# A change to a kernel

A Trainium2 kernel in Tile. Each change is traced through the code before it is run; then its result is given, and at the end why.

## The inputs

From the reference program:

~~~python
kernel_name = 'mk_recurrent_d2_jaxref_r8_4ca49e'
~~~

The reference program's inputs, by name, type and shape:

~~~text
L0_attn_x: float32 [2, 1024, 256]
L0_attn_W_Q: float32 [256, 256]
L0_attn_W_K: float32 [128, 256]
L0_attn_W_V: float32 [128, 256]
L0_attn_W_O: float32 [256, 256]
L0_ffn_lut: float32 [16]
L0_ffn_gate_idx: int32 [688, 256]
L0_ffn_up_idx: int32 [688, 256]
L0_ffn_down_idx: int32 [256, 688]
L1_attn_Wx: float32 [256, 256]
L1_attn_Ww: float32 [256, 256]
L1_attn_bw: float32 [256]
L1_attn_Wk: float32 [256, 256]
L1_attn_Wv: float32 [256, 256]
L1_attn_Wr: float32 [256, 256]
L1_attn_Wout: float32 [256, 256]
L1_attn_gamma: float32 [256]
L1_attn_beta: float32 [256]
L1_ffn_gate_w: float32 [8, 256]
L1_ffn_expert_gate: float32 [8, 176, 256]
L1_ffn_expert_up: float32 [8, 176, 256]
L1_ffn_expert_down: float32 [8, 256, 176]
L1_ffn_shared_gate: float32 [352, 256]
L1_ffn_shared_up: float32 [352, 256]
L1_ffn_shared_down: float32 [256, 352]
~~~

## The kernel

This version passes the check below. Parts that the changes do not touch are left out, as marked.

~~~python
import math
from contextlib import ExitStack
import numpy as np
import concourse.bass as bass
import concourse.tile as tile
from concourse import mybir
from concourse.bass import ts
from concourse._compat import with_exitstack
F32 = mybir.dt.float32
I32 = mybir.dt.int32
AF = mybir.ActivationFunctionType
ALU = mybir.AluOpType
AX = mybir.AxisListType
P = 128
B = 2
S = 1024
NT = B * S
NTC = NT // P
CPB = S // P
E = 256
KC = E // P
NBLK = NT // 512
BC = 512 // P
EPS = 1e-5
HD = 16
KV = 8
SLOT = 32
NQT = 4
HS = 24
INTER = 688
LUT = 16
F0 = [(i * P, min(P, INTER - i * P)) for i in range((INTER + P - 1) // P)]
NF0 = len(F0)
WLUT = 2 * KC * INTER + NF0 * E
NLEV = 7
NE = 8
EI = 176
EXP_CH = NE * EI
SH_CH = 2 * EI
MOE_CH = EXP_CH + SH_CH
F1 = [(i * P, min(P, MOE_CH - i * P)) for i in range((MOE_CH + P - 1) // P)]
NF1 = len(F1)
NFE = EXP_CH // P
C_ID, C_SEL, C_LEV, C_ST = 0, P, 2 * P, 2 * P + 8 * P
C_PRIO = C_ST + P
C_ALL = C_PRIO + NE
def attention(nc, tc, xs, xnT, s_sb, wlut, ident, epst, wqkv_d, rope_d, lut_d, idx_d, wo_d):
    with ExitStack() as st:
        att = st.enter_context(tc.tile_pool(name="att", bufs=1))
        att2 = st.enter_context(tc.tile_pool(name="att2", bufs=2))
        psum = bass.MemoryType.PSUM
        one = st.enter_context(tc.tile_pool(name="one", bufs=3, space=psum))
        two = st.enter_context(tc.tile_pool(name="two", bufs=2, space=psum))
        ctxp = st.enter_context(tc.tile_pool(name="ctxp", bufs=1, space=psum))
        st.enter_context(tc.manual_schedule())
        def bank(name):
            return one.tile([P, 512], F32, tag="one", name=name)
        wqkv = att.tile([P, KC, 512], F32, name="wqkv")
        nc.scalar.dma_start(wqkv, wqkv_d)
        rope = att.tile([P, 2, CPB, 8], F32, name="rope")
        nc.scalar.dma_start(rope, rope_d)
        lut = att.tile([P, LUT], F32, name="lut")
        nc.gpsimd.dma_start(lut, lut_d)
        wo = att.tile([P, KC, E], F32, name="wo")
        nc.gpsimd.dma_start(wo, wo_d)
        knat = []
        for k in range(4):
            kn = att.tile([P, KV, SLOT], F32, name=f"knat{k}")
# ... lines 69 to 72 left out
        for b in range(B):
            qns.append(att.tile([P, NQT, CPB, 4, SLOT], F32, name=f"qn{b}"))
            kTs.append(att.tile([P, 2, S], F32, name=f"kT{b}"))
        vpad = att.tile([P, NTC, KV, SLOT], F32, name="vpad")
# ... lines 77 to 83 left out
        def stats(b):
            mv = att.tile([P, CPB, 2], F32, name=f"mv_a{b}")
            for c in range(CPB):
                bst = att2.tile([P, 6], F32, tag="bst", name=f"bst_a{b}_{c}", bufs=4)
                nc.vector.bn_stats(bst, xs[:, b * CPB + c, :])
                nc.vector.bn_aggr(mv[:, c, :], bst)
            rstd = att.tile([P, CPB], F32, name=f"rstd_a{b}")
            nc.scalar.activation(rstd, mv[:, :, 1], AF.Sqrt, bias=epst)
            nc.vector.reciprocal(rstd, rstd)
            mvs.append(mv)
            rstds.append(rstd)
        xns, rots = {}, {}
        def norm(b, c):
            t = b * CPB + c
            xn = att2.tile([P, E], F32, tag="xn", name=f"xn0_{t}", bufs=4)
            nc.vector.tensor_scalar(
                xn, xs[:, t, :], mvs[b][:, c, 0:1], rstds[b][:, c : c + 1], ALU.subtract, ALU.mult
            )
            xns[t] = xn
        def turn_x(b, c):
            t = b * CPB + c
            ps = bank(f"xnTp_{t}")
            for kc in range(KC):
                for k in range(2):
                    nc.tensor.transpose(
                        ps[:, (2 * kc + k) * P : (2 * kc + k + 1) * P], xns[t + k][:, ts(kc, P)], ident
                    )
            nc.scalar.copy(
                xnT[:, :, t * P : (t + 2) * P], ps.rearrange("p (k s) -> p k s", k=KC)
            )
        def qkv(b, c):
# ... lines 115 to 121 left out
            cs = att2.tile([P, 2, HS, 8], F32, tag="cs", name=f"cs_{t}", bufs=1)
            sn = att2.tile([P, 2, HS, 8], F32, tag="sn", name=f"sn_{t}", bufs=1)
# ... lines 124 to 138 left out
                def heads(a):
                    return a if dst is kn else a.rearrange("p (t i) d -> p t i d", i=4)
# ... lines 141 to 146 left out
        def turn_k(b, c):
            pk = bank(f"kTp_{b}_{c}")
            pkv = pk.rearrange("p (j k s) -> p j k s", j=2, k=2)
            for j in range(2):
                for k in range(2):
                    nc.tensor.transpose(
                        pkv[:, j, k, :], knat[(c + k) % 4][:, ts(j, 4), :], ident
                    )
            nc.scalar.copy(
                kTs[b][:, :, c * P : (c + 2) * P], pk.rearrange("p (j s) -> p j s", j=2)
            )
        LSTEP = WLUT // 8
        codes = {}
        def decode(piece, j):
            at = slice(piece * LSTEP, (piece + 1) * LSTEP)
            if j == 0:
                codes[piece] = att2.tile([P, LSTEP], I32, tag="idx", name=f"idx_{piece}")
                nc.sync.dma_start(codes[piece], idx_d[:, at])
            dst = wlut[:, at]
            if j:
                dst = att2.tile([P, LSTEP], F32, tag="pick", name=f"pick_{piece}_{j}")
# ... lines 168 to 172 left out
        GROUPS = B * NQT
        UNITS = 16 * GROUPS
        qTs, tops, es, cxs, cts, ctxs = {}, {}, {}, {}, {}, {}
        def turn_q(g, h, tag):
            b, T = divmod(g, NQT)
            ps = bank(f"{tag}p_{g}_{h}")
            for c in range(BC):
                nc.tensor.transpose(ps[:, ts(c, P)], qns[b][:, T, BC * h + c], ident)
            qT = att2.tile([P, 512], F32, tag=tag, name=f"{tag}_{g}_{h}")
            nc.scalar.copy(qT, ps)
            qTs[tag, g, h] = qT
        def largest(n, pair):
# ... lines 185 to 187 left out
            if half == 0 and pair == 0:
                tops[g, c] = att2.tile([P, 2, 4], F32, tag="top", name=f"top_{g}_{c}", bufs=4)
            ps = two.tile([P, 2, 512], F32, tag="two", name=f"mx_{n}_{pair}")
# ... lines 191 to 209 left out
        def weigh(n, i):
            g, u = divmod(n, 16)
            b, T = divmod(g, NQT)
            h, c = divmod(u, 8)
            at = slice(SLOT * i, SLOT * (i + 1))
            ps = bank(f"sc_{n}_{i}")
            nc.tensor.matmul(
                ps, kTs[b][at, T // 2, ts(c, P)], qTs["qTb", g, h][at, :], start=True, stop=True
            )
            e = att2.tile([P, 512], F32, tag="e", name=f"e_{n}_{i}", bufs=13)
            nc.scalar.activation(e, ps, AF.Exp, scale=1.0 / math.sqrt(E))
            es[n, i] = e
        def gather(n):
# ... lines 223 to 227 left out
            if c == 0:
                cxs[g, h] = ctxp.tile([P, 512], F32, tag="cx", name=f"cx_{g}_{h}")
# ... lines 230 to 237 left out
            if c == CPB - 1:
                ct = att2.tile([P, 512], F32, tag="ct", name=f"ct_{g}_{h}", bufs=1)
                nc.scalar.copy(ct, cxs.pop((g, h)))
                cts[g, h] = ct
        def divide(g, h):
            b, T = divmod(g, NQT)
            if b not in ctxs:
                ctxs[b] = att.tile([P, CPB, E], F32, tag="ctx", name=f"ctx_{b}")
# ... lines 246 to 250 left out
            rd = att2.tile([P, BC, 4, 1], F32, tag="rd", name=f"rd_{g}_{h}")
# ... lines 252 to 258 left out
        def project(b, c):
# ... lines 260 to 263 left out
            cT = att2.tile([P, KC, P], F32, tag="cT", name=f"cT_{t}")
# ... lines 265 to 271 left out
        AHEAD = 12
# ... lines 273 to 302 left out
        for n in range(0, UNITS + 2, 2):
            on = n < UNITS
            a, m = n, n + AHEAD
            ahead = m < UNITS
            def top(k, pair):
                if ahead:
                    largest(m + k, pair)
            def wt(k, i):
                if on:
                    weigh(a + k, i)
# ... lines 313 to 370 left out
):
    nc = tc.nc
    pers = ctx.enter_context(tc.tile_pool(name="pers", bufs=1))
    def bank2(name):
        return big.tile([P, 2, 512], F32, tag="big", name=name)
    def bank1(name):
        return acc.tile([P, 512], F32, tag="acc", name=name)
    xs = pers.tile([P, NTC, E], F32, name="xs")
    x_v = x_d.rearrange("(c p) e -> p c e", p=P)
    for n in range(NBLK):
        nc.sync.dma_start(xs[:, ts(n, BC), :], x_v[:, ts(n, BC), :])
    cst = pers.tile([P, C_ALL], F32, name="cst")
    nc.gpsimd.dma_start(cst, cst_d)
    ident = cst[:, C_ID : C_ID + P]
    densel = cst[:, C_SEL : C_SEL + P]
    levels = cst[:, C_LEV : C_LEV + 8 * P]
    after = cst[:, C_ST : C_ST + P]
    prio = cst[:, C_PRIO : C_PRIO + NE]
    epst = pers.tile([P, 1], F32, name="epst")
    nc.vector.memset(epst, EPS)
    onet = pers.tile([P, 1], F32, name="onet")
    nc.vector.memset(onet, 1.0)
    xnT = pers.tile([P, KC, NT], F32, name="xnT")
    s_sb = pers.tile([P, NTC, E], F32, name="s_sb")
    small = ctx.enter_context(tc.tile_pool(name="small", bufs=2))
    def row_stats(mv, src, name):
        st = small.tile([P, 6], F32, tag="bst", name=f"bst_{name}", bufs=4)
        nc.vector.bn_stats(st, src)
        nc.vector.bn_aggr(mv, st)
    def inv_std(mv, n, name):
        sd = small.tile([P, NTC], F32, tag="sd", name=f"sd_{name}")
        nc.scalar.activation(sd[:, :n], mv[:, :n, 1], AF.Sqrt, bias=epst)
        rstd = small.tile([P, NTC], F32, tag="rstd", name=f"rstd_{name}")
        nc.vector.reciprocal(rstd[:, :n], sd[:, :n])
        return rstd
    def norm_stats(rows, name):
        mv = small.tile([P, NTC, 2], F32, tag="mv", name=f"mv_{name}")
        for k, src in enumerate(rows):
            row_stats(mv[:, k, :], src, f"{name}_{k}")
        return mv, inv_std(mv, len(rows), name)
    def normalize(out, src, mv, rstd, k):
        nc.vector.tensor_scalar(
            out, src, mv[:, k, 0:1], rstd[:, k : k + 1], ALU.subtract, ALU.mult
        )
    def transpose_block(srcs, name):
        ps = bank2(name)
        for kc in range(KC):
            for k, s in enumerate(srcs):
                nc.tensor.transpose(ps[:, kc, ts(k, P)], s[:, ts(kc, P)], ident)
        return ps
    with tc.tile_pool(name="ffw", bufs=1) as ffw:
        wlut = ffw.tile([P, WLUT], F32, name="wlut")
# ... lines 423 to 428 left out
        big = ctx.enter_context(tc.tile_pool(name="big", bufs=3, space=bass.MemoryType.PSUM))
        acc = ctx.enter_context(tc.tile_pool(name="acc", bufs=2, space=bass.MemoryType.PSUM))
        with tc.tile_pool(name="ff0", bufs=2) as ff0:
            for n in range(NBLK):
                hT = ff0.tile([P, NF0, 512], F32, tag="hT", name=f"h0_{n}")
                for f, (lo, sz) in enumerate(F0):
# ... lines 435 to 444 left out
                    sg = ff0.tile([P, 512], F32, tag="sg", name=f"sg0_{n}_{f}")
                    nc.scalar.activation(sg[:sz], ps[:sz, 0, :], AF.Silu)
                    nc.vector.tensor_tensor(hT[:sz, f, :], sg[:sz], ps[:sz, 1, :], ALU.mult)
                for k in range(BC):
# ... lines 449 to 458 left out
                    g = ff0.tile([P, E], F32, tag="g", name=f"g0_{t}")
                    nc.scalar.activation(g, po[:, 0:E], AF.Silu)
                    sgt = ff0.tile([P, E], F32, tag="sgt", name=f"sgt0_{t}")
                    nc.gpsimd.tensor_tensor(sgt, s_sb[:, t, :], g, ALU.mult)
                    nc.gpsimd.tensor_tensor(xs[:, t, :], xs[:, t, :], sgt, ALU.add)
    moe = ctx.enter_context(tc.tile_pool(name="moe", bufs=1))
    wg1 = moe.tile([P, KC, MOE_CH], F32, name="wg1")
    wu1 = moe.tile([P, KC, MOE_CH], F32, name="wu1")
    esel = moe.tile([NE, EXP_CH], F32, name="esel")
    comb = moe.tile([P, NTC, NE], F32, name="comb")
    with tc.tile_pool(name="rec", bufs=1) as rec, tc.tile_pool(name="rec2", bufs=2) as rec2:
        gate = rec.tile([P, KC, NE], F32, name="gate")
        nc.sync.dma_start(gate, gate_d)
        gb = rec.tile([P, 2, KC], F32, name="gb")
        nc.sync.dma_start(gb, gb_d)
        w1 = rec.tile([P, KC, 6, E], F32, name="w1")
        nc.sync.dma_start(w1, w1_d)
        bw = rec.tile([P, E], F32, name="bw")
        nc.sync.dma_start(bw, bw_d)
        msk = rec.tile([P, NLEV, P], I32, name="msk")
        nc.sync.dma_start(msk, msk_d)
        nc.sync.dma_start(wg1, wg_d)
        nc.sync.dma_start(wu1, wu_d)
        nc.sync.dma_start(esel, esel_d)
        def normed(t, name):
            xn = rec2.tile([P, E], F32, tag="xn", name=name, bufs=4)
            normalize(xn, xs[:, t, :], mva, ra, t)
            return xn
        mva, ra = norm_stats([xs[:, t, :] for t in range(NTC)], "b")
        mvb = small.tile([P, NTC, 2], F32, tag="mvb", name="mvb", bufs=1)
# ... lines 489 to 506 left out
        RS = [P, NTC, NE]
        def wide(ap):
            return ap.unsqueeze(2).to_broadcast(RS)
        def rt(name, shape=RS):
            return rec.tile(shape, F32, name=name)
        prow = prio.unsqueeze(1).to_broadcast(RS)
        lg, mx, sm, pr = rt("lg"), rt("mx", [P, NTC]), rt("sm", [P, NTC]), rt("pr")
# ... lines 514 to 523 left out
        for k in range(2):
# ... lines 525 to 530 left out
            if k == 0:
                nc.vector.scalar_tensor_tensor(left, hot, -2.0, pr, ALU.mult, ALU.add)
                src = left
            tops.append(m)
            hots.append(hot)
        den = rt("den", [P, NTC])
        nc.vector.tensor_tensor(den, tops[0], tops[1], ALU.add)
        nc.vector.tensor_scalar(den, den, 1e-20, None, ALU.add)
        nc.vector.reciprocal(den, den)
        nc.vector.tensor_tensor(hots[0], hots[0], hots[1], ALU.add)
        nc.vector.tensor_tensor(pr, pr, hots[0], ALU.mult)
        nc.vector.tensor_tensor(comb, pr, wide(den), ALU.mult)
        def block(n):
            rows, tcs = [], list(range(n * BC, (n + 1) * BC))
            for t in tcs:
                xn = normed(t, f"xn1b_{t}")
                x2 = rec2.tile([P, E], F32, tag="x2", name=f"x2_{t}", bufs=4)
                normalize(x2, xn, mvb, rb, t)
                rows.append(x2)
            ps = transpose_block(rows, f"x2Tp_{n}")
            x2T = rec.tile([P, KC, 512], F32, tag="x2T", name=f"x2T_{n}")
            for kc in range(KC):
                nc.vector.tensor_scalar(
                    x2T[:, kc, :],
                    ps[:, kc, :],
                    gb[:, 0, kc : kc + 1],
                    gb[:, 1, kc : kc + 1],
                    ALU.mult,
                    ALU.add,
                )
            def project_T(which, name):
                pp = bank2(name)
                for m in range(KC):
                    for kc in range(KC):
                        nc.tensor.matmul(
                            pp[:, m, :],
                            w1[:, kc, which, ts(m, P)],
                            x2T[:, kc, :],
                            start=(kc == 0),
                            stop=(kc == KC - 1),
                        )
                return pp
            wxT = rec.tile([P, KC, 512], F32, tag="tmp", name=f"wxT_{n}")
            nc.vector.tensor_copy(wxT, project_T(0, f"wxp_{n}"))
            rT = rec2.tile([P, KC, 512], F32, tag="rT", name=f"rT_{n}")
            nc.scalar.activation(rT, project_T(1, f"rp_{n}"), AF.Sigmoid)
            kT = rec2.tile([P, KC, 512], F32, tag="kT1", name=f"kT1_{n}")
            nc.vector.tensor_copy(kT, project_T(2, f"kp_{n}"))
            kv = rec2.tile([P, BC, 2 * E], F32, tag="kv", name=f"kv_{n}")
            z = rec2.tile([P, BC, E], F32, tag="z", name=f"z_{n}")
            for k, t in enumerate(tcs):
                pp = bank2(f"kvz_{t}")
                for kc in range(KC):
                    nc.tensor.matmul(
                        pp[:, 0, :],
                        x2T[:, kc, ts(k, P)],
                        w1[:, kc, 2:4, :],
                        start=(kc == 0),
                        stop=(kc == KC - 1),
                    )
                for kc in range(KC):
                    nc.tensor.matmul(
                        pp[:, 1, 0:E],
                        wxT[:, kc, ts(k, P)],
                        w1[:, kc, 4, :],
                        start=(kc == 0),
                        stop=(kc == KC - 1),
                    )
                nc.scalar.copy(kv[:, k, :], pp[:, 0, :])
                nc.vector.tensor_tensor(z[:, k, :], pp[:, 1, 0:E], bw, ALU.add)
            az = rec.tile([P, BC, E], F32, tag="tmp", name=f"az_{n}")
            nc.vector.scalar_tensor_tensor(az, z, -1.0, z, ALU.mult, ALU.max)
            nc.scalar.activation(az, az, AF.Exp, scale=-1.0)
            nc.scalar.activation(az, az, AF.Ln, bias=onet)
            nc.vector.scalar_tensor_tensor(z, z, 0.0, az, ALU.max, ALU.add)
            return rT, kT, kv, z
        st, blocks = [], {}
        for b in range(B):
            s = rec.tile([P, 2, P], F32, name=f"state{b}")
            nc.gpsimd.memset(s, 0.0)
            st.append(s)
        for c in range(CPB):
            for b in range(B):
                t = b * CPB + c
                if c % BC == 0:
                    blocks[b] = block(t // BC)
                rT, kT1, kv, spl = blocks[b]
                k4 = c % BC
                tok = ts(k4, P)
                rdec, kdec, tot = [], [], []
                for m in range(2):
                    ps = bank2(f"dec_{t}_{m}")
                    for h in range(2):
                        nc.tensor.matmul(
                            ps[:, h, :],
                            spl[:, k4, ts(m, P)],
                            levels[:, ts(h, 512)],
                            start=True,
                            stop=True,
                        )
                    d = rec2.tile([P, 8, P], F32, tag=f"dec{m}", name=f"d_{t}_{m}")
                    nc.scalar.activation(
                        d, ps.rearrange("p h (l s) -> p (h l) s", s=P), AF.Exp, scale=-1.0
                    )
                    k = rec2.tile([P, NLEV, P], F32, tag=f"kdec{m}", name=f"k_{t}_{m}")
                    nc.gpsimd.tensor_tensor(
                        k,
                        d[:, 0:NLEV, :],
                        kT1[:, m : m + 1, tok].to_broadcast([P, NLEV, P]),
                        ALU.mult,
                    )
                    end = rec2.tile([P, 1], F32, tag=f"end{m}", name=f"end_{t}_{m}")
                    nc.gpsimd.tensor_copy(end, d[:, NLEV, P - 1 : P])
                    nc.vector.tensor_tensor(
                        d, d, rT[:, m : m + 1, tok].to_broadcast([P, 8, P]), ALU.mult
                    )
                    rdec.append(d)
                    kdec.append(k)
                    tot.append(end)
                pe = bank1(f"kend_{t}")
                nc.tensor.matmul(pe[:, 0:E], after, spl[:, k4, :], start=True, stop=True)
                kend = rec2.tile([P, E], F32, tag="kend", name=f"ke_{t}")
                nc.scalar.activation(kend, pe[:, 0:E], AF.Exp, scale=-1.0)
                nc.gpsimd.tensor_tensor(kend, kend, kv[:, k4, 0:E], ALU.mult)
                w = rec2.tile([P, 2, 2, P], F32, tag="w", name=f"w_{t}")
                for lp in range(4):
                    ps = bank2(f"lev_{t}_{lp}")
                    psv = ps.rearrange("p a (l m s) -> p a l m s", l=2, m=2)
                    for l2 in range(2):
                        lev = 2 * lp + l2 - 1
                        for m in range(2):
                            for par in range(2):
                                at = slice(64 * par, 64 * (par + 1))
                                if lev < 0:
                                    lhsT, rhs = kT1[at, m, tok], rT[at, m, tok]
                                else:
                                    lhsT, rhs = kdec[m][at, lev, :], rdec[m][at, lev, :]
                                nc.tensor.matmul(
                                    psv[:, par, l2, m, :], lhsT, rhs, start=True, stop=True
                                )
                    for l2 in range(2):
                        lev = 2 * lp + l2 - 1
                        if lev < 0:
                            nc.vector.tensor_tensor(
                                w,
                                psv[:, :, l2],
                                ident.unsqueeze(1).unsqueeze(1).to_broadcast([P, 2, 2, P]),
                                ALU.mult,
                            )
                        else:
                            nc.vector.copy_predicated(
                                w,
                                msk[:, lev, :].unsqueeze(1).unsqueeze(1).to_broadcast([P, 2, 2, P]),
                                psv[:, :, l2],
                            )
                py = bank2(f"y_{t}")
                for m in range(2):
                    nc.tensor.matmul(
                        py[:, m, 0:P], st[b][:, m, :], rdec[m][:, NLEV, :], start=True, stop=False
                    )
                    for par in range(2):
                        at = slice(64 * par, 64 * (par + 1))
                        lo = E + P * m + 64 * par
                        nc.tensor.matmul(
                            py[at, m, 0:P],
                            kv[:, k4, lo : lo + 64],
                            w[:, par, m, :],
                            start=False,
                            stop=True,
                        )
                yT = rec2.tile([P, 2, P], F32, tag="yT", name=f"yT_{t}")
                nc.scalar.copy(yT, py[:, :, 0:P])
                pu = bank1(f"up_{t}")
                for m in range(2):
                    nc.tensor.matmul(
                        pu[:, ts(m, P)],
                        kend[:, ts(m, P)],
                        kv[:, k4, E + P * m : E + P * (m + 1)],
                        start=True,
                        stop=True,
                    )
                for m in range(2):
                    for par in range(2):
                        at = slice(64 * par, 64 * (par + 1))
                        nc.vector.scalar_tensor_tensor(
                            st[b][at, m, at],
                            st[b][at, m, at],
                            tot[m][at],
                            pu[at, P * m + 64 * par : P * m + 64 * (par + 1)],
                            ALU.mult,
                            ALU.add,
                        )
                po = bank1(f"s1_{t}")
                for m in range(2):
                    nc.tensor.matmul(
                        po[:, 0:E], yT[:, m, :], w1[:, m, 5, :], start=(m == 0), stop=(m == 1)
                    )
                nc.scalar.copy(s_sb[:, t, :], po[:, 0:E])
    with tc.tile_pool(name="ff1", bufs=2) as ff1:
        out_v = out_d.rearrange("(c p) e -> p c e", p=P)
        wd1 = ff1.tile([P, NF1, E], F32, name="wd1", bufs=1)
        nc.sync.dma_start(wd1, wd_d)
        for n in range(NBLK):
            combT = ff1.tile([NE, 512], F32, tag="combT", name=f"combT_{n}")
            pc = bank1(f"combTp_{n}")
            for k in range(BC):
                nc.tensor.matmul(
                    pc[:NE, ts(k, P)], comb[:, n * BC + k, :], ident, start=True, stop=True
                )
            nc.vector.tensor_copy(combT, pc[:NE, :])
            hT = ff1.tile([P, NF1, 512], F32, tag="hT1", name=f"h1_{n}")
            for f, (lo, sz) in enumerate(F1):
# ... lines 743 to 752 left out
                sg = ff1.tile([P, 512], F32, tag="sg1", name=f"sg1_{n}_{f}")
# ... lines 754 to 765 left out
            for k in range(BC):
# ... lines 767 to 776 left out
                g = ff1.tile([P, E], F32, tag="g1", name=f"g1_{t}")
                nc.scalar.activation(g, po[:, 0:E], AF.Silu)
                nc.gpsimd.tensor_tensor(g, s_sb[:, t, :], g, ALU.mult)
                o = ff1.tile([P, E], F32, tag="o", name=f"o_{t}")
                nc.gpsimd.tensor_tensor(o, xs[:, t, :], g, ALU.add)
                nc.sync.dma_start(out_v[:, t, :], o)
def _chunks(w, n):
    return np.ascontiguousarray(w.reshape((n, P) + w.shape[1:]).swapaxes(0, 1))
def _qkv_rows():
    q = np.empty((2, 2 * KV, 8), np.int64)
    k = np.empty((2, KV, 8), np.int64)
    for half in range(2):
        for dd in range(8):
# ... lines 790 to 794 left out
            for h in range(KV):
                k[half, h, dd] = d * KV + h
    v = np.array([[d * KV + h for d in range(HD)] for h in range(KV)])
    return q, k, v
def _constants():
    f = np.float32
    pos = np.arange(S, dtype=f)
    freq = f(1.0) / np.power(f(10000.0), np.arange(0, 8, dtype=f) * f(2.0) / f(HD))
    ang = (pos[:, None] * freq[None, :]).astype(f)
    rope = np.stack([_chunks(np.cos(ang).astype(f), CPB), _chunks(np.sin(ang).astype(f), CPB)], 1)
    cst = np.zeros((P, C_ALL), f)
    cst[:, C_ID : C_ID + P] = np.eye(P, dtype=f)
    for m in range(P):
        cst[SLOT * (m // SLOT) + HD, C_SEL + m] = 1.0
    u = np.arange(P)[:, None]
    t = np.arange(P)[None, :]
    msk = np.zeros((P, NLEV, P), np.int32)
    for lev in range(NLEV):
        m = 1 << lev
        second = (t // m) % 2 == 1
        lo = np.where(second, (t // m) * m, t + 1)
        hi = np.where(second, t, (t // m + 1) * m - 1)
        cst[:, C_LEV + lev * P : C_LEV + (lev + 1) * P] = (u >= lo) & (u <= hi)
        msk[:, lev, :] = (u // (2 * m) == t // (2 * m)) & ((u // m) % 2 == 0) & second
    cst[:, C_LEV + NLEV * P : C_LEV + 8 * P] = u <= t
    cst[:, C_ST : C_ST + P] = u > t
    cst[:, C_PRIO:] = np.arange(NE, 0, -1)
    esel = np.zeros((NE, EXP_CH), f)
    esel[np.arange(EXP_CH) // EI, np.arange(EXP_CH)] = 1.0
    return rope, cst, esel, msk
def _arrays(i):
    rq, rk, rv = _qkv_rows()
    wq, wk, wv = i["L0_attn_W_Q"], i["L0_attn_W_K"], i["L0_attn_W_V"]
    qk = np.concatenate([wq[rq], wk[rk]], axis=1).reshape(384, E)
    wqkv = np.concatenate([qk, wv[rv].reshape(P, E)], axis=0).T
    rows = [
        ((4 * (T // 2) + s) * 2 + T % 2) * HD + d for T in range(NQT) for s in range(4) for d in range(HD)
    ]
    wo = _chunks(i["L0_attn_W_O"][:, rows].T, KC)
    down = np.zeros((NF0 * P, E), i["L0_ffn_down_idx"].dtype)
    down[:INTER] = i["L0_ffn_down_idx"].T
    idx = np.concatenate(
        [
            _chunks(i["L0_ffn_gate_idx"].T, KC).reshape(P, -1),
            _chunks(i["L0_ffn_up_idx"].T, KC).reshape(P, -1),
            _chunks(down, NF0).reshape(P, -1),
        ],
        axis=1,
    )
    w1 = np.stack([i[f"L1_attn_{n}"] for n in ("Wx", "Wr", "Wk", "Wv", "Ww", "Wout")], axis=1)
    gb = np.stack([i["L1_attn_gamma"].reshape(KC, P).T, i["L1_attn_beta"].reshape(KC, P).T], 1)
    def rows(experts, shared):
        return np.concatenate([i[experts].reshape(EXP_CH, E), i[shared]], axis=0).T
    wd = np.zeros((NF1 * P, E), np.float32)
    wd[:EXP_CH] = i["L1_ffn_expert_down"].transpose(0, 2, 1).reshape(EXP_CH, E)
    wd[EXP_CH:MOE_CH] = i["L1_ffn_shared_down"].T
    rope, cst, esel, msk = _constants()
    arrays = {
        "x": i["L0_attn_x"].reshape(NT, E),
        "wqkv": _chunks(wqkv, KC),
        "wo": wo,
        "rope": rope,
        "lut": np.broadcast_to(i["L0_ffn_lut"][None, :], (P, LUT)),
        "idx": idx,
        "w1": _chunks(w1, KC),
        "gb": gb,
        "bw": np.broadcast_to(i["L1_attn_bw"][None, :], (P, E)),
# ... lines 862 to 864 left out
        "wd": _chunks(wd, NF1),
        "cst": cst,
        "esel": esel,
        "msk": msk,
    }
    return {f"in_{n}": np.ascontiguousarray(a) for n, a in arrays.items()}
def kernel(**inputs):
    import concourse.bacc as bacc
# ... lines 873 to 875 left out
    args = [
        nc.dram_tensor(n, a.shape, mybir.dt.from_np(a.dtype), kind="ExternalInput").ap()
        for n, a in arrays.items()
    ]
    out = nc.dram_tensor("out_x", (NT, E), F32, kind="ExternalOutput").ap()
# ... lines 881 to 885 left out
~~~

## The check

Each version is built for the chip and then run in the instruction-level simulator with its race detector on. The run must end, and the outputs must be finite and agree with the reference within bounds. A version can fail by a data race, a semaphore race, a deadlock, NaN or inf, wrong values, a read of memory that it has not written, or a refusal by the build. The simulator fills memory that was never written with NaN and refuses most reads of bytes that still belong to an earlier tile. Tile gives a tile its slot at its first write; tiles of one tag take their slots in the order in which the code first writes them, while other ready work may be reordered; a deadlock over slots is found when the kernel is built.

## Change 1, to the kernel above

~~~diff
--- before.py
+++ after.py
@@ -33,6 +33,8 @@
 NF0 = len(F0)
 WLUT = 2 * KC * INTER + NF0 * E
 NLEV = 7
+HALF = P // 2
+NH = 64
 NE = 8
 EI = 176
 EXP_CH = NE * EI
@@ -41,8 +43,8 @@
 F1 = [(i * P, min(P, MOE_CH - i * P)) for i in range((MOE_CH + P - 1) // P)]
 NF1 = len(F1)
 NFE = EXP_CH // P
-C_ID, C_SEL, C_LEV, C_ST = 0, P, 2 * P, 2 * P + 8 * P
-C_PRIO = C_ST + P
+C_ID = 0
+C_PRIO = P
 C_ALL = C_PRIO + NE
 def attention(nc, tc, xs, xnT, s_sb, wlut, ident, epst, wqkv_d, rope_d, lut_d, idx_d, wo_d):
     with ExitStack() as st:
@@ -382,14 +384,9 @@
     cst = pers.tile([P, C_ALL], F32, name="cst")
     nc.gpsimd.dma_start(cst, cst_d)
     ident = cst[:, C_ID : C_ID + P]
-    densel = cst[:, C_SEL : C_SEL + P]
-    levels = cst[:, C_LEV : C_LEV + 8 * P]
-    after = cst[:, C_ST : C_ST + P]
     prio = cst[:, C_PRIO : C_PRIO + NE]
     epst = pers.tile([P, 1], F32, name="epst")
     nc.vector.memset(epst, EPS)
-    onet = pers.tile([P, 1], F32, name="onet")
-    nc.vector.memset(onet, 1.0)
     xnT = pers.tile([P, KC, NT], F32, name="xnT")
     s_sb = pers.tile([P, NTC, E], F32, name="s_sb")
     small = ctx.enter_context(tc.tile_pool(name="small", bufs=2))
@@ -473,9 +470,9 @@
         nc.sync.dma_start(gb, gb_d)
         w1 = rec.tile([P, KC, 6, E], F32, name="w1")
         nc.sync.dma_start(w1, w1_d)
-        bw = rec.tile([P, E], F32, name="bw")
+        bw = rec.tile([P, KC], F32, name="bw")
         nc.sync.dma_start(bw, bw_d)
-        msk = rec.tile([P, NLEV, P], I32, name="msk")
+        msk = rec.tile([P, NLEV, HALF], I32, name="msk")
         nc.sync.dma_start(msk, msk_d)
         nc.sync.dma_start(wg1, wg_d)
         nc.sync.dma_start(wu1, wu_d)
@@ -540,7 +537,30 @@
         nc.vector.tensor_tensor(hots[0], hots[0], hots[1], ALU.add)
         nc.vector.tensor_tensor(pr, pr, hots[0], ALU.mult)
         nc.vector.tensor_tensor(comb, pr, wide(den), ALU.mult)
-        def block(n):
+        nbw = rec.tile([P, KC], F32, name="nbw")
+        nc.vector.tensor_scalar(nbw, bw, -1.0, None, ALU.mult)
+        wxw = rec.tile([P, KC, E], F32, name="wxw")
+        ps = bank1("wxwp")
+        psv = ps.rearrange("p (k d) -> p k d", k=KC)
+        for kc in range(KC):
+            for k in range(KC):
+                nc.tensor.matmul(
+                    psv[:, kc, :],
+                    w1[:, k, 0, ts(kc, P)],
+                    w1[:, k, 4, :],
+                    start=(k == 0),
+                    stop=(k == KC - 1),
+                )
+        nc.scalar.copy(wxw, psv)
+        zero = rec.tile([P, KC, NH], F32, name="zero")
+        nc.vector.memset(zero, 0.0)
+        rds = []
+        for b in range(B):
+            rd = rec.tile([P, 2, KC, 512], F32, name=f"rd{b}")
+            nc.gpsimd.memset(rd, 0.0)
+            rds.append(rd)
+        carry = [zero, zero]
+        def inputs(b, n):
             rows, tcs = [], list(range(n * BC, (n + 1) * BC))
             for t in tcs:
                 xn = normed(t, f"xn1b_{t}")
@@ -548,7 +568,7 @@
                 normalize(x2, xn, mvb, rb, t)
                 rows.append(x2)
             ps = transpose_block(rows, f"x2Tp_{n}")
-            x2T = rec.tile([P, KC, 512], F32, tag="x2T", name=f"x2T_{n}")
+            x2T = rec2.tile([P, KC, 512], F32, tag="x2T", name=f"x2T_{n}")
             for kc in range(KC):
                 nc.vector.tensor_scalar(
                     x2T[:, kc, :],
@@ -558,174 +578,198 @@
                     ALU.mult,
                     ALU.add,
                 )
-            def project_T(which, name):
+            def project_T(w, name):
                 pp = bank2(name)
                 for m in range(KC):
                     for kc in range(KC):
                         nc.tensor.matmul(
                             pp[:, m, :],
-                            w1[:, kc, which, ts(m, P)],
+                            w[:, kc, ts(m, P)],
                             x2T[:, kc, :],
                             start=(kc == 0),
                             stop=(kc == KC - 1),
                         )
                 return pp
-            wxT = rec.tile([P, KC, 512], F32, tag="tmp", name=f"wxT_{n}")
-            nc.vector.tensor_copy(wxT, project_T(0, f"wxp_{n}"))
+            ad = rec2.tile([P, KC, 512], F32, tag="ad", name=f"ad_{n}")
+            pp = project_T(wxw, f"zp_{n}")
+            for m in range(KC):
+                nc.scalar.activation(
+                    ad[:, m, :], pp[:, m, :], AF.Sigmoid, bias=nbw[:, m : m + 1], scale=-1.0
+                )
             rT = rec2.tile([P, KC, 512], F32, tag="rT", name=f"rT_{n}")
-            nc.scalar.activation(rT, project_T(1, f"rp_{n}"), AF.Sigmoid)
-            kT = rec2.tile([P, KC, 512], F32, tag="kT1", name=f"kT1_{n}")
-            nc.vector.tensor_copy(kT, project_T(2, f"kp_{n}"))
-            kv = rec2.tile([P, BC, 2 * E], F32, tag="kv", name=f"kv_{n}")
-            z = rec2.tile([P, BC, E], F32, tag="z", name=f"z_{n}")
-            for k, t in enumerate(tcs):
-                pp = bank2(f"kvz_{t}")
-                for kc in range(KC):
-                    nc.tensor.matmul(
-                        pp[:, 0, :],
-                        x2T[:, kc, ts(k, P)],
-                        w1[:, kc, 2:4, :],
-                        start=(kc == 0),
-                        stop=(kc == KC - 1),
-                    )
-                for kc in range(KC):
-                    nc.tensor.matmul(
-                        pp[:, 1, 0:E],
-                        wxT[:, kc, ts(k, P)],
-                        w1[:, kc, 4, :],
-                        start=(kc == 0),
-                        stop=(kc == KC - 1),
-                    )
-                nc.scalar.copy(kv[:, k, :], pp[:, 0, :])
-                nc.vector.tensor_tensor(z[:, k, :], pp[:, 1, 0:E], bw, ALU.add)
-            az = rec.tile([P, BC, E], F32, tag="tmp", name=f"az_{n}")
-            nc.vector.scalar_tensor_tensor(az, z, -1.0, z, ALU.mult, ALU.max)
-            nc.scalar.activation(az, az, AF.Exp, scale=-1.0)
-            nc.scalar.activation(az, az, AF.Ln, bias=onet)
-            nc.vector.scalar_tensor_tensor(z, z, 0.0, az, ALU.max, ALU.add)
-            return rT, kT, kv, z
-        st, blocks = [], {}
-        for b in range(B):
-            s = rec.tile([P, 2, P], F32, name=f"state{b}")
-            nc.gpsimd.memset(s, 0.0)
-            st.append(s)
-        for c in range(CPB):
-            for b in range(B):
-                t = b * CPB + c
-                if c % BC == 0:
-                    blocks[b] = block(t // BC)
-                rT, kT1, kv, spl = blocks[b]
-                k4 = c % BC
-                tok = ts(k4, P)
-                rdec, kdec, tot = [], [], []
-                for m in range(2):
-                    ps = bank2(f"dec_{t}_{m}")
-                    for h in range(2):
+            nc.scalar.activation(rT, project_T(w1[:, :, 1, :], f"rp_{n}"), AF.Sigmoid)
+            kd = rec2.tile([P, KC, 512], F32, tag="kd", name=f"kd_{n}")
+            nc.scalar.copy(kd, project_T(w1[:, :, 2, :], f"kp_{n}"))
+            v = rec2.tile([P, BC, E], F32, tag="v", name=f"v_{n}")
+            for k in range(0, BC, 2):
+                pp = bank1(f"vp_{n}_{k}")
+                ppv = pp.rearrange("p (k d) -> p k d", k=2)
+                for k2 in range(2):
+                    for kc in range(KC):
                         nc.tensor.matmul(
-                            ps[:, h, :],
-                            spl[:, k4, ts(m, P)],
-                            levels[:, ts(h, 512)],
+                            ppv[:, k2, :],
+                            x2T[:, kc, ts(k + k2, P)],
+                            w1[:, kc, 3, :],
+                            start=(kc == 0),
+                            stop=(kc == KC - 1),
+                        )
+                nc.scalar.copy(v[:, k : k + 2, :], ppv)
+            for par in range(2):
+                at = slice(64 * par, 64 * (par + 1))
+                nc.vector.tensor_tensor(rds[b][at, par], rT[at], ad[at], ALU.mult)
+            w = rec2.tile([P, BC, KC, 2, P], F32, tag="w", name=f"w_{n}")
+            for m in range(KC):
+                ps = bank2(f"dia_{n}_{m}")
+                psv = ps.rearrange("p a (c s) -> p a c s", c=BC)
+                for c in range(BC):
+                    for par in range(2):
+                        at = slice(64 * par, 64 * (par + 1))
+                        nc.tensor.matmul(
+                            psv[:, par, c, :],
+                            kd[at, m, ts(c, P)],
+                            rT[at, m, ts(c, P)],
                             start=True,
                             stop=True,
                         )
-                    d = rec2.tile([P, 8, P], F32, tag=f"dec{m}", name=f"d_{t}_{m}")
-                    nc.scalar.activation(
-                        d, ps.rearrange("p h (l s) -> p (h l) s", s=P), AF.Exp, scale=-1.0
+                nc.vector.tensor_tensor(
+                    w[:, :, m].rearrange("p c a s -> p a c s"),
+                    psv,
+                    ident.unsqueeze(1).unsqueeze(1).to_broadcast([P, 2, BC, P]),
+                    ALU.mult,
+                )
+            return ad, kd, v, w
+        def level(b, n, lev):
+            ad, kd, v, w = blocks[n]
+            rd, m = rds[b], 1 << lev
+            ps = bank2(f"lev_{n}_{lev}")
+            psv = ps.rearrange("p h (c a s) -> p (h c) a s", c=BC, a=2)
+            for c in range(BC):
+                for pr in range(KC):
+                    nc.tensor.matmul(
+                        psv[:, c * KC + pr],
+                        kd[:, pr, ts(c, P)],
+                        rd[:, :, pr, ts(c, P)].rearrange(
+                            "p a (n h s) -> p a n h s", h=2, s=m
+                        )[:, :, :, 1, :],
+                        start=True,
+                        stop=True,
                     )
-                    k = rec2.tile([P, NLEV, P], F32, tag=f"kdec{m}", name=f"k_{t}_{m}")
-                    nc.gpsimd.tensor_tensor(
-                        k,
-                        d[:, 0:NLEV, :],
-                        kT1[:, m : m + 1, tok].to_broadcast([P, NLEV, P]),
-                        ALU.mult,
+            nb = HALF // m
+            nc.vector.copy_predicated(
+                w.rearrange("p c r a (n h s) -> p (c r a) n h s", h=2, s=m)[:, :, :, 1, :],
+                msk[:, lev, :]
+                .rearrange("p (n s) -> p n s", s=m)
+                .unsqueeze(1)
+                .to_broadcast([P, 16, nb, m]),
+                ps.rearrange("p h (q n s) -> p (h q) n s", n=nb, s=m),
+            )
+            if lev == 0:
+                dec = ad.rearrange("p r (n h) -> p (r n) h", h=2)
+            else:
+                dec = sums[n].rearrange("p r (n h) -> p (r n) h", h=2)
+            rv = rd.rearrange("p a r (n h s) -> p a (r n) h s", h=2, s=m)
+            kv = kd.rearrange("p r (n h s) -> p (r n) h s", h=2, s=m)
+            q = 512 // m
+            for par in range(2):
+                nc.vector.tensor_tensor(
+                    rv[:, par, :, 1, :],
+                    rv[:, par, :, 1, :],
+                    dec[:, :, 0:1].to_broadcast([P, q, m]),
+                    ALU.mult,
+                )
+            nc.vector.tensor_tensor(
+                kv[:, :, 0, :], kv[:, :, 0, :], dec[:, :, 1:2].to_broadcast([P, q, m]), ALU.mult
+            )
+            up = rec2.tile([P, KC, 256 // m], F32, tag=f"up{lev}", name=f"up_{n}_{lev}")
+            nc.vector.tensor_tensor(
+                up.rearrange("p r n -> p (r n)"), dec[:, :, 0], dec[:, :, 1], ALU.mult
+            )
+            sums[n] = up
+        def outputs(b, n):
+            ad, kd, v, w = blocks[n]
+            rd = rds[b]
+            pt = bank2(f"kTp_{n}")
+            for c in range(BC):
+                for m in range(KC):
+                    nc.tensor.transpose(
+                        pt[:, c // 2, (c % 2 * KC + m) * P : (c % 2 * KC + m + 1) * P],
+                        kd[:, m, ts(c, P)],
+                        ident,
                     )
-                    end = rec2.tile([P, 1], F32, tag=f"end{m}", name=f"end_{t}_{m}")
-                    nc.gpsimd.tensor_copy(end, d[:, NLEV, P - 1 : P])
-                    nc.vector.tensor_tensor(
-                        d, d, rT[:, m : m + 1, tok].to_broadcast([P, 8, P]), ALU.mult
-                    )
-                    rdec.append(d)
-                    kdec.append(k)
-                    tot.append(end)
-                pe = bank1(f"kend_{t}")
-                nc.tensor.matmul(pe[:, 0:E], after, spl[:, k4, :], start=True, stop=True)
-                kend = rec2.tile([P, E], F32, tag="kend", name=f"ke_{t}")
-                nc.scalar.activation(kend, pe[:, 0:E], AF.Exp, scale=-1.0)
-                nc.gpsimd.tensor_tensor(kend, kend, kv[:, k4, 0:E], ALU.mult)
-                w = rec2.tile([P, 2, 2, P], F32, tag="w", name=f"w_{t}")
-                for lp in range(4):
-                    ps = bank2(f"lev_{t}_{lp}")
-                    psv = ps.rearrange("p a (l m s) -> p a l m s", l=2, m=2)
-                    for l2 in range(2):
-                        lev = 2 * lp + l2 - 1
-                        for m in range(2):
-                            for par in range(2):
-                                at = slice(64 * par, 64 * (par + 1))
-                                if lev < 0:
-                                    lhsT, rhs = kT1[at, m, tok], rT[at, m, tok]
-                                else:
-                                    lhsT, rhs = kdec[m][at, lev, :], rdec[m][at, lev, :]
-                                nc.tensor.matmul(
-                                    psv[:, par, l2, m, :], lhsT, rhs, start=True, stop=True
-                                )
-                    for l2 in range(2):
-                        lev = 2 * lp + l2 - 1
-                        if lev < 0:
-                            nc.vector.tensor_tensor(
-                                w,
-                                psv[:, :, l2],
-                                ident.unsqueeze(1).unsqueeze(1).to_broadcast([P, 2, 2, P]),
-                                ALU.mult,
-                            )
-                        else:
-                            nc.vector.copy_predicated(
-                                w,
-                                msk[:, lev, :].unsqueeze(1).unsqueeze(1).to_broadcast([P, 2, 2, P]),
-                                psv[:, :, l2],
-                            )
-                py = bank2(f"y_{t}")
-                for m in range(2):
-                    nc.tensor.matmul(
-                        py[:, m, 0:P], st[b][:, m, :], rdec[m][:, NLEV, :], start=True, stop=False
-                    )
+            ke = rec2.tile([P, BC, E], F32, tag="ke", name=f"ke_{n}", bufs=1)
+            nc.scalar.copy(ke.rearrange("p (h c) d -> p h (c d)", h=2), pt)
+            pu = bank1(f"add_{n}")
+            puv = pu.rearrange("p (c m j) -> p c m j", c=BC, m=KC)
+            for c in range(BC):
+                for m in range(KC):
                     for par in range(2):
                         at = slice(64 * par, 64 * (par + 1))
-                        lo = E + P * m + 64 * par
+                        ch = slice(P * m + 64 * par, P * m + 64 * (par + 1))
                         nc.tensor.matmul(
-                            py[at, m, 0:P],
-                            kv[:, k4, lo : lo + 64],
-                            w[:, par, m, :],
+                            puv[at, c, m, :], ke[:, c, ch], v[:, c, ch], start=True, stop=True
+                        )
+            st = rec2.tile([P, BC, KC, NH], F32, tag="st", name=f"st_{n}")
+            states = [carry[b]] + [st[:, c] for c in range(BC)]
+            for c in range(BC):
+                for m in range(KC):
+                    nc.vector.scalar_tensor_tensor(
+                        st[:, c, m, :],
+                        states[c][:, m, :],
+                        sums[n][:, m, c : c + 1],
+                        puv[:, c, m, :],
+                        ALU.mult,
+                        ALU.add,
+                    )
+            carry[b] = st[:, BC - 1]
+            py = bank2(f"y_{n}")
+            pyv = py.rearrange("p m (c s) -> p m c s", c=BC)
+            for c in range(BC):
+                for m in range(KC):
+                    for par in range(2):
+                        at = slice(64 * par, 64 * (par + 1))
+                        ch = slice(P * m + 64 * par, P * m + 64 * (par + 1))
+                        nc.tensor.matmul(
+                            pyv[at, m, c, :],
+                            v[:, c, ch],
+                            w[:, c, m, par, :],
+                            start=True,
+                            stop=False,
+                        )
+                for m in range(KC):
+                    for par in range(2):
+                        at = slice(64 * par, 64 * (par + 1))
+                        nc.tensor.matmul(
+                            pyv[at, m, c, :],
+                            states[c][at, m, :],
+                            rd[at, par, m, ts(c, P)],
                             start=False,
                             stop=True,
                         )
-                yT = rec2.tile([P, 2, P], F32, tag="yT", name=f"yT_{t}")
-                nc.scalar.copy(yT, py[:, :, 0:P])
-                pu = bank1(f"up_{t}")
-                for m in range(2):
-                    nc.tensor.matmul(
-                        pu[:, ts(m, P)],
-                        kend[:, ts(m, P)],
-                        kv[:, k4, E + P * m : E + P * (m + 1)],
-                        start=True,
-                        stop=True,
-                    )
-                for m in range(2):
-                    for par in range(2):
-                        at = slice(64 * par, 64 * (par + 1))
-                        nc.vector.scalar_tensor_tensor(
-                            st[b][at, m, at],
-                            st[b][at, m, at],
-                            tot[m][at],
-                            pu[at, P * m + 64 * par : P * m + 64 * (par + 1)],
-                            ALU.mult,
-                            ALU.add,
+            yT = rec2.tile([P, KC, 512], F32, tag="yT", name=f"yT_{n}", bufs=1)
+            nc.scalar.copy(yT, py)
+            for k in range(0, BC, 2):
+                po = bank1(f"s1_{n}_{k}")
+                pov = po.rearrange("p (k d) -> p k d", k=2)
+                for k2 in range(2):
+                    for m in range(KC):
+                        nc.tensor.matmul(
+                            pov[:, k2, :],
+                            yT[:, m, ts(k + k2, P)],
+                            w1[:, m, 5, :],
+                            start=(m == 0),
+                            stop=(m == KC - 1),
                         )
-                po = bank1(f"s1_{t}")
-                for m in range(2):
-                    nc.tensor.matmul(
-                        po[:, 0:E], yT[:, m, :], w1[:, m, 5, :], start=(m == 0), stop=(m == 1)
-                    )
-                nc.scalar.copy(s_sb[:, t, :], po[:, 0:E])
+                nc.scalar.copy(s_sb[:, n * BC + k : n * BC + k + 2, :], pov)
+        blocks, sums = {}, {}
+        for i in range(CPB // BC):
+            pair = [(b, b * CPB // BC + i) for b in range(B)]
+            for b, n in pair:
+                blocks[n] = inputs(b, n)
+            for lev in range(NLEV):
+                for b, n in pair:
+                    level(b, n, lev)
+            for b, n in pair:
+                outputs(b, n)
     with tc.tile_pool(name="ff1", bufs=2) as ff1:
         out_v = out_d.rearrange("(c p) e -> p c e", p=P)
         wd1 = ff1.tile([P, NF1, E], F32, name="wd1", bufs=1)
@@ -804,21 +848,12 @@
     rope = np.stack([_chunks(np.cos(ang).astype(f), CPB), _chunks(np.sin(ang).astype(f), CPB)], 1)
     cst = np.zeros((P, C_ALL), f)
     cst[:, C_ID : C_ID + P] = np.eye(P, dtype=f)
-    for m in range(P):
-        cst[SLOT * (m // SLOT) + HD, C_SEL + m] = 1.0
+    cst[:, C_PRIO:] = np.arange(NE, 0, -1)
+    msk = np.zeros((P, NLEV, HALF), np.int32)
     u = np.arange(P)[:, None]
-    t = np.arange(P)[None, :]
-    msk = np.zeros((P, NLEV, P), np.int32)
     for lev in range(NLEV):
-        m = 1 << lev
-        second = (t // m) % 2 == 1
-        lo = np.where(second, (t // m) * m, t + 1)
-        hi = np.where(second, t, (t // m + 1) * m - 1)
-        cst[:, C_LEV + lev * P : C_LEV + (lev + 1) * P] = (u >= lo) & (u <= hi)
-        msk[:, lev, :] = (u // (2 * m) == t // (2 * m)) & ((u // m) % 2 == 0) & second
-    cst[:, C_LEV + NLEV * P : C_LEV + 8 * P] = u <= t
-    cst[:, C_ST : C_ST + P] = u > t
-    cst[:, C_PRIO:] = np.arange(NE, 0, -1)
+        t = np.array([t for t in range(P) if t >> lev & 1])[None, :]
+        msk[:, lev, :] = (u >> lev + 1 == t >> lev + 1) & (u >> lev & 1 == 0)
     esel = np.zeros((NE, EXP_CH), f)
     esel[np.arange(EXP_CH) // EI, np.arange(EXP_CH)] = 1.0
     return rope, cst, esel, msk
@@ -841,7 +876,9 @@
         ],
         axis=1,
     )
-    w1 = np.stack([i[f"L1_attn_{n}"] for n in ("Wx", "Wr", "Wk", "Wv", "Ww", "Wout")], axis=1)
+    w1 = np.stack(
+        [i["L1_attn_Wx"].T] + [i[f"L1_attn_{n}"] for n in ("Wr", "Wk", "Wv", "Ww", "Wout")], axis=1
+    )
     gb = np.stack([i["L1_attn_gamma"].reshape(KC, P).T, i["L1_attn_beta"].reshape(KC, P).T], 1)
     def rows(experts, shared):
         return np.concatenate([i[experts].reshape(EXP_CH, E), i[shared]], axis=0).T
@@ -858,7 +895,7 @@
         "idx": idx,
         "w1": _chunks(w1, KC),
         "gb": gb,
-        "bw": np.broadcast_to(i["L1_attn_bw"][None, :], (P, E)),
+        "bw": i["L1_attn_bw"].reshape(KC, P).T,
         "gate": _chunks(i["L1_ffn_gate_w"].T, KC),
         "wg": _chunks(rows("L1_ffn_expert_gate", "L1_ffn_shared_gate"), KC),
         "wu": _chunks(rows("L1_ffn_expert_up", "L1_ffn_shared_up"), KC),
~~~

### Trace

**Step 1. The hunks in order.**
- Constants: `HALF` = 64, `NH` = 64. `C_ID` = 0, `C_PRIO` = 128, `C_ALL` = 136. `C_SEL`, `C_LEV`, `C_ST` go.
- Setup: the `densel`, `levels`, `after` and `onet` views or tiles go.
- `bw` becomes `[P, KC]`, `msk` becomes `[P, 7, 64]`.
- New in `rec`: `nbw`, `wxw`, `zero`, `rd0`, `rd1`. There is one `bank1` tile, `wxwp`.
- `inputs(b, n)` replaces `block(n)`: tags `x2T`, `ad`, `rT`, `kd`, `v`, `w` in `rec2` (two slots each), and PSUM tiles `zp`, `rp`, `kp`, `vp`, `dia`.
- `level(b, n, lev)`: PSUM `lev`, tags `up0` to `up6`, in-place updates of `rd` and `kd`.
- `outputs(b, n)`: `kTp`, `add`, `y`, `s1` in PSUM; tags `ke` (bufs=1), `st`, `yT` (bufs=1); the Python list `carry`.
- A driver loop over `CPB // BC` trips.
- Host: `cst`, `msk`, transposed `Wx`, new `bw` layout.

**Step 2. Removed names.** Does a printed line still use `levels`, `after`, `onet` or `densel`? All printed uses of the first, second and third were in the removed block. No printed line uses `densel`, and `attention` takes no such argument. The bodies of `divide`, `gather`, `_arrays`, `kernel` and others are partly left out and are not guessed at.

**Step 3. Space.** The tightest phase is `rec`. Relative to the passing version, bytes per partition:
- `cst`: 5664 to 544, so -5120.
- `rec`: `bw` -1024, `msk` -1792, `x2T` -4096, `tmp` -4096, states -2048; `wxw` +2048, `zero` +512, two `rd` of 2·2·512·4 = 8192 each, +16384. Net +5888, plus small pads.
- `rec2`: apart from the small `end` tiles, out go `kT1` 8192, `kv` 16384, `z` 8192, `dec` 16384, `kdec` 14336, `kend` 2048, old `w` 4096, old `yT` 2048 = 71680. In come `x2T`, `ad`, `kd`, `v` at 8192 each, `w` 16384, `up` 2·4064 = 8128, `ke` 4096, `st` 4096, `yT` 4096 = 69568. Net about -2112.

The sum is about -1344, so the new version needs less than one that fitted.

**Step 4. The combined weight.** `wxwp` sums `w1[:, k, 0, ts(kc, P)]`ᵀ times `w1[:, k, 4, :]`. With slot 0 holding `Wx.T`, this gives rows of Wx·Ww for input chunk `kc`. The second group's `start=True` clears only bits, and the first group is already complete. `Sigmoid(-z - bw)` equals the old exp(-softplus(z + bw)), with `nbw` written before use.

**Step 5. Level indices.** At `lev = 0`, m = 1, nb = 64: the rhs is 2·64·1 = 128 columns, and `psv[:, c * KC + pr]` holds 2·64. At `lev = 3`, m = 8, nb = 8 and q = 64; `sums[n]` from level 2 is `[P, 2, 64]`, which pairs into 64 rows. At `lev = 6`, m = 64, nb = 1, q = 8, and `up` is `[P, 2, 4]`. The PSUM index (h q) equals (c·2 + r)·2 + a, the same as `(c r a)` of `w`. The mask lists t with bit `lev` set in ascending order, matching `h = 1`. The decay algebra agrees: `rd` begins as r·a_t and gains the first half's product, while `kd` gains the second half's.

**Step 6. Zero halves of `rd`.** Who writes the half that `rds[b][at, par]` skips? `nc.gpsimd.memset(rd, 0.0)` writes it, and the later products only multiply zero by finite values. That closes a read of unwritten bytes.

**Step 7. PSUM.** In `dia`, `par` selects the bank, so the two 64-row tiles write different banks. In `y`, for each c the four `start=True` matmuls cover bank m and the quadrants of `at`; the matching `start=False` ones follow before the next c clears bits. The Trainium skill's PSUM page says `first_mm` clears bits, not data, so completed columns stay. The state matmuls use row tile 0 for partitions 0–63 and row tile 64 for 64–127 of the same bank. That page measures collisions per bank × quadrant, and the quadrants differ, but it also quotes a stricter AWS rule that different row tiles may not access one bank together. This remains a small possible concern.

**Step 8. Trips of the driver.** `CPB // BC` = 2. `b * CPB // BC + i` gives:
- i = 0: (b 0, n 0), (b 1, n 2).
- i = 1: (b 0, n 1), (b 1, n 3).

So `st` tiles are first written in the order `st_0`, `st_2`, `st_1`, `st_3`.

**Step 9. Does `carry` outlive its slot?** The tile is `st = rec2.tile([P, BC, KC, NH], F32, tag="st", name=f"st_{n}")`, with no `bufs`, so it has the pool's two slots.
- `outputs(0, 0)`: `states[0]` is `zero`; `st_0` takes slot 0; `carry[0] = st[:, BC - 1]` is a view of `st_0`, not a copy.
- `outputs(1, 2)`: `st_2` takes slot 1; `carry[1]` is a view of `st_2`.
- `outputs(0, 1)`: `st_1` needs a slot at its first write. That write is the `scalar_tensor_tensor` with c = 0, m = 0, writing `st[:, 0, 0, :]` and reading `states[0][:, 0, :]`, which is `st_0[:, 3, 0, :]`.

Slot 0 is freed only once every accessor of `st_0` has finished. This same instruction is an accessor, as are the m = 1 instruction and the c = 0 state matmuls of `y_1`. Slot 1 holds `st_2`, whose last readers belong to `outputs(1, 3)`; that call's `st_3` is first written after `st_1` in tag order. Neither slot can become free.

**Step 10. Could reordering avoid it?** The write that needs the slot is itself a reader of the tile holding it, so no order of other ready work helps. No copy to another tile intervenes between `carry[b] = st[:, BC - 1]` and `states = [carry[b]] + ...`.

**Step 11. Other tags over the same trips.** `ad`, `kd`, `v` and `w` of block 0 are last read in `outputs(0, 0)`, before `inputs(0, 1)` needs a slot. `up6` of block 0 is also last read there. `ke` and `yT` with one slot are consumed within each call. Only `st` carries across trips.

**Step 12. Weighing.** The arithmetic, indices and space hold up on the printed lines. The row-tile concern is only possible and would come at run time. The circular wait for a slot of tag `st` holds on every schedule and is met while the kernel is built. The forecast is a deadlock over slots at the first write of `st_1`.

Verdict before the run: it deadlocks (chance of passing: 4 in 100).

### Result

The version deadlocked.

~~~text
DeadlockException: Deadlock detected!
Tile st_1_6796 (needed by I-6797, InstTensorScalarPtr from kernel.py::715) is waiting for a slot of tag 'st' of pool 'rec2' (bufs=2); all of that tag's slots are held by st_0_6246, st_2_6330.
Tile gu1_0_1_6962 (needed by I-6963, InstMatmult from kernel.py::790) is waiting for a slot of tag 'big' of pool 'big' (bufs=3); all of that tag's slots are held by gu1_0_0_6951, y_1_6805, y_3_6889.
If the tiles on a line above must be live at the same time, raise bufs= for their tag or give some of them another tag.
  line 918, in kernel: with tile.TileContext(nc) as tc:
~~~

## Trying a fix

Step 9 found this: `st_1` waits for tag `st` of `rec2`, whose bufs=2 slots are `st_0` and `st_2`, both held through `carry`. The `big` line, with `y_1` and `y_3`, follows from it. A repair must carry the state outside tag `st`, within step 3's space.

~~~diff
--- before.py
+++ after.py
@@ -553,12 +553,12 @@
                 )
         nc.scalar.copy(wxw, psv)
-        zero = rec.tile([P, KC, NH], F32, name="zero")
-        nc.vector.memset(zero, 0.0)
-        rds = []
+        rds, carry = [], []
         for b in range(B):
             rd = rec.tile([P, 2, KC, 512], F32, name=f"rd{b}")
             nc.gpsimd.memset(rd, 0.0)
             rds.append(rd)
-        carry = [zero, zero]
+            s = rec.tile([P, KC, NH], F32, name=f"state{b}")
+            nc.vector.memset(s, 0.0)
+            carry.append(s)
         def inputs(b, n):
             rows, tcs = [], list(range(n * BC, (n + 1) * BC))
@@ -721,5 +721,4 @@
                         ALU.add,
                     )
-            carry[b] = st[:, BC - 1]
             py = bank2(f"y_{n}")
             pyv = py.rearrange("p m (c s) -> p m c s", c=BC)
@@ -746,4 +745,5 @@
                             stop=True,
                         )
+            nc.vector.tensor_copy(carry[b], st[:, BC - 1])
             yT = rec2.tile([P, KC, 512], F32, tag="yT", name=f"yT_{n}", bufs=1)
             nc.scalar.copy(yT, py)
~~~

Each `st_{n}` now has its last reader inside its own `outputs` call, so two slots suffice. The copy stands after every matmul that reads the old `carry[b]`, so the values hold. Two 512-byte states replace `zero`, adding 512 bytes to a total about 1344 below the passing version; a third `st` slot would add 2048 and exceed it. The main remaining risk is the pair of row tiles writing one bank of `y`, in different quadrants, which the deadlock hid. Chance of passing: 87 in 100.

The patched version passed the check.

The run confirms that `st_1` and `st_3` get slots and that the values agree; it was not run on a chip. The patch cures the fault for the check. It gives up carrying the state without a copy: each `outputs` call adds one, ordered after the y matmuls that read the old state. "A repair must carry the state outside tag `st`" is too strong: a third slot also breaks the wait. It costs 2048 bytes, which puts the `rec` phase some 600 to 700 above the passing version's. The check reported no other fault.

## Why change 1 failed

Tile gives a slot at the first write and frees it only when every accessor of the tile in it has finished. A first write that reads such a tile cannot free the slot it needs. Before the change, `state{b}` was one lasting tile in `rec` for each b, updated in place, so no carried state sat in a rotating slot.

On a chip. The build stops while the instructions are being ordered, so no program exists and nothing reaches a chip.

The trace in hindsight. The forecast was right, by the right cause. Steps 8 to 10 decided it: block order, two slots, and a first write that reads the tile holding its slot.

Step 11 is false in "`ad`, `kd`, `v` and `w` of block 0 are last read in `outputs(0, 0)`". `ad` is last read in `level` at `lev == 0`; `outputs` only unpacks it. Step 3's "`bw` -1024" should be -1016, since `[P, KC]` keeps 8 bytes. The net and the sum carry that 8-byte slip.

Step 7's row-tile doubt about `y` also stands in the patched version. Its pass reports nothing there but settles nothing about the chip. The pass also supports steps 3 to 6 on space and values.

To carry over. When a change carries a view of a rotating tile into the next trip, count the tiles of its tag that are live at the next first write, the carried ones of every stream that shares the tag included. If they fill the slots, check whether that write itself, or anything that must come after it, still uses each tile holding a slot.
